# A change to a kernel

A Trainium2 kernel in raw Bass. Each change is traced through the code before it is run; then its result is given, and at the end why.

## The inputs

The reference program's inputs, by name, type and shape:

~~~text
dense_ctx: float32 [512, 16]
ids: int32 [512, 39]
tbl_0: float32 [125000, 16]
tbl_1: float32 [1000, 16]
tbl_2: float32 [1250, 16]
tbl_3: float32 [12500, 16]
tbl_4: float32 [1250, 16]
tbl_5: float32 [1000, 16]
tbl_6: float32 [125000, 16]
tbl_7: float32 [1250, 16]
tbl_8: float32 [1000, 16]
tbl_9: float32 [1000, 16]
tbl_10: float32 [1000, 16]
tbl_11: float32 [12500, 16]
tbl_12: float32 [125000, 16]
tbl_13: float32 [12500, 16]
tbl_14: float32 [1250, 16]
tbl_15: float32 [125000, 16]
tbl_16: float32 [12500, 16]
tbl_17: float32 [1250, 16]
tbl_18: float32 [1250, 16]
tbl_19: float32 [125000, 16]
tbl_20: float32 [1250, 16]
tbl_21: float32 [1250, 16]
tbl_22: float32 [12500, 16]
tbl_23: float32 [1000, 16]
tbl_24: float32 [12500, 16]
tbl_25: float32 [125000, 16]
tbl_26: float32 [1250, 16]
tbl_27: float32 [125000, 16]
tbl_28: float32 [12500, 16]
tbl_29: float32 [125000, 16]
tbl_30: float32 [125000, 16]
tbl_31: float32 [1250, 16]
tbl_32: float32 [1000, 16]
tbl_33: float32 [125000, 16]
tbl_34: float32 [1000, 16]
tbl_35: float32 [125000, 16]
tbl_36: float32 [12500, 16]
tbl_37: float32 [1250, 16]
tbl_38: float32 [12500, 16]
W_top1: float32 [272, 512]
b_top1: float32 [512]
W_top2: float32 [512, 256]
b_top2: float32 [256]
W_top3: float32 [256, 1]
L0_rec_W0: float32 [1521, 128]
L0_rec_W1: float32 [4992, 128]
~~~

## The kernel

This version passes the check below. Parts that the changes do not touch are left out, as marked.

~~~python
from contextlib import ExitStack
import concourse.bass as bass
import concourse.mybir as mybir
import numpy as np
F = 39
D = 16
B = 512
O = 128
P = 128
TILES = B // P
PARTS = 3
R = PARTS * F
PAIRS = F * (F + 1) // 2
PT = -(-PAIRS // P)
REST = PAIRS - (PT - 1) * P
REST_AT = (0, F, 2 * F)
REST_LO = 64
REST_ROWS = 96
ROWS = [P] * (PT - 1) + [REST_ROWS]
assert REST <= F and REST_AT[1] >= 32 and REST_AT[1] + REST <= REST_LO <= REST_AT[2] and REST_AT[2] + REST <= REST_ROWS
CH = 512
CB = CH // D
CPT = P // CB
CHUNKS = TILES * CPT
SUBS = CH // P
SB = P // D
GW = F + 1
STEPS = CHUNKS * PT
SPT = CPT * PT
LAG = 5
B_RING = 2
DIRECT = [[], [], [], []]
WHOLE = 2
Z_LAG = 2
Z_RING = Z_LAG + 2
LEAD = 1
RING = LAG + 2
CUTS = [[16, 32], [14, 27], [14, 27], [14, 27]]
W1_PIECES = 3
W0_AT = 2
COPY_XI = PT - 1 + LAG
TURN_XI = COPY_XI + 2
REST_XI = TURN_XI + 1
G_AT = [TURN_XI + 4 + 2 * r for r in range(CH // P)]
TURN_A = 1
REST_XT = TURN_A + 1
FILL_A = 4
LAST = STEPS - PT + G_AT[-1] + 1
SPLIT_AT = [9, 16, 23]
SPLIT_STEP = [1, 1, 2]
X_AT = [25, 26]
A_AT = 27
S2_AT = SPT - PT + G_AT[-1] + 1
S2_STEPS = [SPT - 2] * (TILES - 2) + [12]
MLP_AT = S2_AT + SPT * (TILES - 2) + 16
HID1, HID2, DC = 512, 256, 16
H1T, H2T = HID1 // P, HID2 // P
CTX_CHUNK = 6
CTX_AT = 9 * PT
CTX_ROWS = 96
XJ = 2
def direct(s):
    return s % PT in DIRECT[s // (CPT * PT)]
SPLITS = [sum(not direct(q) for q in range(s)) for s in range(STEPS)]
DIRECT_STEPS = [s for s in range(STEPS) if direct(s)]
def chunk_at(s, offset):
    i, rest = divmod(s - offset, PT)
    return i if rest == 0 and 0 <= i < CHUNKS else None
def build(nc, ids, tables, order, dense_t, w0_pair, w0_mirror, w1,
          wt1, bt1, wt2, bt2, wt3, select, ident16, ident32, out):
    f32, bf16, f32r, i32 = mybir.dt.float32, mybir.dt.bfloat16, mybir.dt.float32r, mybir.dt.int32
    ACT, ALU = mybir.ActivationFunctionType, mybir.AluOpType
    groups = [list(zip([0] + cuts, cuts + [F])) for cuts in CUTS]
    split_no = {}
    for bt in range(TILES):
        for k in range(len(groups[bt])):
            split_no[bt, k] = len(split_no)
    ctx = ExitStack()
    with ctx:
        def sb(name, shape, dt=f32):
            return ctx.enter_context(nc.sbuf_tensor(name, shape, dt))
        def bank(name):
            return ctx.enter_context(nc.psum_tensor(name, [P, 512], f32))
        def sem(name):
            return ctx.enter_context(nc.semaphore(name))
        ids_sb = sb("ids_sb", [P, TILES, F], i32)
        emb = sb("emb", [P, TILES, F * D])
        ctx_whole = emb[0:CTX_ROWS, 0:2, :].rearrange("p t c -> p (t c)")[:, 0:2 * B].rearrange("p (j c) -> p j c", j=2)
        parts = sb("parts", [P, PARTS, F * D], bf16)
        xs = sb("xs", [R, 2, P, D], bf16)
        xa = sb("xa", [P, 2, P, D])
        sel = sb("sel", [R, PT + 1, P], bf16)
        id16 = sb("id16", [P, P], bf16)
        id32 = sb("id32", [P, P])
# ... lines 95 to 97 left out
        w0p = sb("w0p", [P, PT, O])
        w0m = sb("w0m", [P, PT, O])
# ... lines 100 to 106 left out
        diag = sb("diag", [P, 2, 2, SUBS, SB, GW], f32r)
        g = sb("g", [O, 2, GW, P])
        w1_sb = sb("w1_sb", [O, F, O])
        z1 = sb("z1", [O, B])
# ... lines 111 to 113 left out
        wt1_sb = sb("wt1_sb", [P, 2, HID1])
        wt1c_sb = sb("wt1c_sb", [CTX_ROWS, HID1], f32r)
        wt2_sb = sb("wt2_sb", [P, H1T, HID2])
        wt3_sb = sb("wt3_sb", [P, H2T])
        bt1_sb = sb("bt1_sb", [P, H1T])
        bt2_sb = sb("bt2_sb", [P, H2T])
        hidden = g[:, 0, :, :].rearrange("p m b -> p (m b)")
        h1 = hidden[:, 0:H1T * B].rearrange("p (k b) -> p k b", b=B)
        h2 = hidden[:, H1T * B:(H1T + H2T) * B].rearrange("p (k b) -> p k b", b=B)
        y_sb = sb("y_sb", [1, B])
        b_bank = [bank(f"b_bank{j}") for j in range(B_RING)]
        l1_bank = [bank(f"l1_bank{j}") for j in range(2)]
        turn_bank = bank("turn_bank")
        xi_bank = bank("xi_bank")
        g_bank = bank("g_bank")
        s2_bank = bank("s2_bank")
        turn_banks = [turn_bank, xi_bank, g_bank]
        ids_in = sem("ids_in")
        consts_in = sem("consts_in")
        w0_in = sem("w0_in")
        w1_in = sem("w1_in")
        mlp_in = sem("mlp_in")
        gathered = {key: sem(f"gathered{key[0]}_{key[1]}") for key in split_no}
        ctx_zeroed = sem("ctx_zeroed")
        ctx_in = sem("ctx_in")
        ctx_rounded = sem("ctx_rounded")
        ctx_split = sem("ctx_split")
        zero_src = sem("zero_src")
        hi_cast = sem("hi_cast")
        rest1 = sem("rest1")
        mid_cast = sem("mid_cast")
        lo_cast = sem("lo_cast")
        turn_filled = [sem(f"turn_filled{k}") for k in range(3)]
        turn_taken = [sem(f"turn_taken{k}") for k in range(3)]
        chunk0_taken = sem("chunk0_taken")
        xt_hi_done = sem("xt_hi_done")
        w0_summed = sem("w0_summed")
        w0_rounded = sem("w0_rounded")
        w0_split = sem("w0_split")
        zeroed = sem("zeroed")
        ones_set = sem("ones_set")
        selected = sem("selected")
        product = sem("product")
# ... lines 157 to 185 left out
        fill = {job: (k, n) for k, jobs in enumerate(fills) for n, job in enumerate(jobs)}
        def after(sems, *job):
            k, n = fill[job]
            return sems[k], n + 1
        GATE = [0, 3 * P, B]
        MLP_MM = H1T + H2T + 1
        mlp_bank = [*b_bank, l1_bank[0], s2_bank, *b_bank]
        @block.gpsimd
        def _(pool):
            pool.wait_ge(ids_in, 16)
            for bt in range(TILES):
                for k, (lo, hi) in enumerate(groups[bt]):
                    for n in range(lo, hi):
                        nc.gpsimd.indirect_dma_start(
                            emb[:, bt, n * D:(n + 1) * D], None, tables[order[n]],
                            bass.IndirectOffsetOnAxis(ids_sb[:, bt, order[n]:order[n] + 1], 0)
                        ).then_inc(gathered[bt, k], 16)
        @block.sync
        def _(sp):
            sp.dma_start(ids_sb[:], ids).then_inc(ids_in, 16)
            sp.dma_start(sel[:], select).then_inc(consts_in, 16)
            sp.dma_start(id16[:], ident16).then_inc(consts_in, 16)
            sp.dma_start(id32[:], ident32).then_inc(consts_in, 16)
            sp.dma_start(w0p[:], w0_pair.rearrange("t p o -> p t o")).then_inc(w0_in, 16)
            sp.dma_start(w0m[:], w0_mirror.rearrange("t p o -> p t o")).then_inc(w0_in, 16)
            sp.wait_ge(zero_src, 1)
            sp.dma_start(diag[:].rearrange("p i h s b m -> p (i h s) (b m)").bitcast(f32),
                         z1[:, 0:SB * GW].unsqueeze(1).broadcast_to([P, 4 * SUBS, SB * GW])).then_inc(zeroed, 16)
            sp.dma_start(wt1_sb[:], wt1[0:2 * P, :].rearrange("(k p) h -> p k h", p=P)).then_inc(mlp_in, 16)
            sp.dma_start(wt2_sb[:], wt2.rearrange("(k p) h -> p k h", p=P)).then_inc(mlp_in, 16)
            sp.dma_start(wt3_sb[:], wt3).then_inc(mlp_in, 16)
            sp.dma_start(bt1_sb[:], bt1).then_inc(mlp_in, 16)
            sp.dma_start(bt2_sb[:], bt2).then_inc(mlp_in, 16)
            sp.wait_ge(zeroed, 16)
            sp.wait_ge(ones_set, 2)
            for i in range(CHUNKS):
                sp.wait_ge(*after(turn_taken, "xt", i, 0))
                if i >= 2:
                    sp.wait_ge(g_summed, SUBS * (i - 1))
                for b in range(SB):
                    sp.dma_start(diag[b * D:(b + 1) * D, i % 2, :, :, b, :].bitcast(f32),
                                 xt[b * D:(b + 1) * D, i % 2, :, :, :].bitcast(f32)).then_inc(diag_in[i % 2], 16)
                if i == CTX_CHUNK:
                    sp.wait_ge(ctx_zeroed, 1)
                    for lo in range(0, CTX_ROWS, 32):
                        sp.dma_start(ctx_whole[lo:lo + DC, 0, :], dense_t).then_inc(ctx_in, 16)
                        sp.dma_start(ctx_whole[lo:lo + DC, 1, :], wt1[2 * P:2 * P + DC, :]).then_inc(ctx_in, 16)
                if i < W1_PIECES:
                    m = slice(i * F // W1_PIECES, (i + 1) * F // W1_PIECES)
                    sp.dma_start(w1_sb[:, m, :], w1.rearrange("(m n) o -> n m o", n=O)[:, m, :]).then_inc(w1_in, 16)
            sp.wait_ge(y_copied, 2)
            sp.dma_start(out.rearrange("b o -> o b"), y_sb[:]).then_inc(y_out, 16)
            sp.wait_ge(y_out, 16)
        @block.scalar
        def _(act):
            def cast_hi(bt, k):
                lo, hi = (n * D for n in groups[bt][k])
                act.wait_ge(gathered[bt, k], hi - lo)
                if bt:
                    act.wait_ge(*after(turn_filled, "x", bt - 1, XJ - 1))
                nc.scalar.activation(parts[:, 0, lo:hi], emb[:, bt, lo:hi], ACT.Copy).then_inc(hi_cast, 1)
            def cast_mid(bt, k):
                lo, hi = (n * D for n in groups[bt][k])
                act.wait_ge(rest1, split_no[bt, k] + 1)
                nc.scalar.activation(parts[:, 1, lo:hi], emb[:, bt, lo:hi], ACT.Copy).then_inc(mid_cast, 1)
            def take_x(bt, k, first=0, signal=None):
                end = CB if signal else P
                act.wait_ge(*after(turn_filled, "x", bt, k))
                nc.scalar.activation(
                    xs[:, bt % 2, first:end, k * D // XJ:(k + 1) * D // XJ],
                    turn_banks[k][0:R, :].bitcast(bf16).rearrange("p (d b) -> p b d", b=P)[:, first:end, :],
                    ACT.Copy).then_inc(signal or turn_taken[k], 1)
            def take_a(i):
                bt, c = divmod(i, CPT)
                act.wait_ge(*after(turn_filled, "a", i, 0))
                k = fill["a", i, 0][0]
                nc.scalar.activation(xa[:, bt % 2, c * CB:(c + 1) * CB, :],
                                     turn_banks[k][:].rearrange("p (b d) -> p b d", d=D),
                                     ACT.Copy).then_inc(turn_taken[k], 1)
            def take_xt(i):
                act.wait_ge(*after(turn_filled, "xt", i, 0))
                if i >= 2:
                    act.wait_ge(diag_in[i % 2], 16 * SB * (i // 2))
                nc.scalar.activation(xt[:, i % 2, 0, :, 0:F],
                                     turn_bank[:, 0:SUBS * GW].rearrange("p (s m) -> p s m", m=GW)[:, :, 0:F],
                                     ACT.Copy).then_inc(xt_hi_done, 1)
            for k in range(len(groups[0])):
                cast_hi(0, k)
                cast_mid(0, k)
            act.wait_ge(w0_summed, 1)
            nc.scalar.activation(w0_hi[:], w0p[:], ACT.Copy).then_inc(w0_rounded, 1)
            take_x(0, 0, signal=chunk0_taken)
            take_a(0)
            take_x(0, 0, first=CB)
            def round_z(s):
                rows = ROWS[s % PT]
                if direct(s):
                    return
                at = SPLITS[s] % Z_RING
                act.wait_ge(product, s + 1)
                if s >= RING:
                    act.wait_ge(l1_used, s - RING + 1)
                nc.scalar.activation(z_hi[0:rows, s % RING, :], z[0:rows, at, :], ACT.Copy).then_inc(rounded, 1)
            def take_g(j):
                bt, block = divmod(j, CPT * SUBS)
                act.wait_ge(g_summed, j + 1)
                if bt >= 2 and block == 0:
                    act.wait_ge(s2_done, bt - 1)
                    act.wait_ge(z_copied, 2 * (bt - 1))
                nc.scalar.activation(g[:, bt % 2, :, block * SB:(block + 1) * SB],
                                     g_bank[:, 0:SB * GW].rearrange("p (b m) -> p m b", m=GW),
                                     ACT.Copy).then_inc(g_copied, 1)
            def take_xi(i):
                act.wait_ge(l1_used, PT * (i + 1))
                if i:
                    act.wait_ge(*after(turn_filled, "xi", i - 1, 0))
                nc.scalar.activation(xi[:], l1_bank[i % 2][:], ACT.Copy).then_inc(xi_copied, 1)
            def round_xit(i):
                act.wait_ge(*after(turn_filled, "xi", i, 0))
                if i >= 2:
                    act.wait_ge(g_summed, SUBS * (i - 1))
                nc.scalar.activation(xit_hi[:, i % 2, :], xi_bank[:], ACT.Copy).then_inc(xit_hi_done, 1)
            def relu(m, k):
                lo, hi = GATE[m:m + 2]
                if m == 0 and k == 0:
                    act.wait_ge(mlp_in, 16 * 5)
                    act.wait_ge(s2_done, TILES - 1)
                act.wait_ge(mlp_mm, MLP_MM * m + k + 1)
                h, bias, j = (h1, bt1_sb, k) if k < H1T else (h2, bt2_sb, k - H1T)
                nc.scalar.activation(h[:, j, lo:hi], mlp_bank[k][:, 0:hi - lo], ACT.Relu,
                                     bias=bias[:, j:j + 1]).then_inc(mlp_act, 1)
            for s in range(LAST):
# ... lines 318 to 333 left out
                if (i := chunk_at(s, FILL_A)) is not None and (i + 1) % CPT:
                    take_a(i + 1)
                if bt + 1 < TILES:
                    for k, at in enumerate(SPLIT_AT):
                        if v == at:
                            cast_hi(bt + 1, k)
                        if v == at + SPLIT_STEP[1]:
                            cast_mid(bt + 1, k)
                    for k, at in enumerate(X_AT):
                        if v == at:
                            take_x(bt + 1, k)
# ... lines 345 to 350 left out
        @block.vector
        def _(dve):
            def rest_hi(bt, k):
                lo, hi = (n * D for n in groups[bt][k])
                dve.wait_ge(hi_cast, split_no[bt, k] + 1)
                nc.vector.tensor_sub(emb[:, bt, lo:hi], emb[:, bt, lo:hi], parts[:, 0, lo:hi]).then_inc(rest1, 1)
            def rest_mid(bt, k):
                lo, hi = (n * D for n in groups[bt][k])
                dve.wait_ge(mid_cast, split_no[bt, k] + 1)
                if bt:
                    dve.wait_ge(*after(turn_filled, "x", bt - 1, XJ - 1))
                nc.vector.tensor_sub(parts[:, 2, lo:hi], emb[:, bt, lo:hi], parts[:, 1, lo:hi]).then_inc(lo_cast, 1)
            nc.vector.memset(z1[:, 0:SB * GW], 0.0).then_inc(zero_src, 1)
            nc.vector.memset(xt[:, :, 0, :, F:GW].bitcast(f32), 1.0).then_inc(ones_set, 1)
            nc.vector.memset(xt[:, :, 1, :, F:GW].bitcast(f32), 0.0).then_inc(ones_set, 1)
            for k in range(len(groups[0])):
                rest_hi(0, k)
                rest_mid(0, k)
            dve.wait_ge(w0_in, 32)
            nc.vector.tensor_add(w0p[:], w0p[:], w0m[:]).then_inc(w0_summed, 1)
            def take_x(first, end, signal):
                dve.wait_ge(*after(turn_filled, "x", 0, 1))
                nc.vector.tensor_copy(
                    xs[:, 0, first:end, D // XJ:D],
                    turn_banks[1][0:R, :].bitcast(bf16).rearrange("p (d b) -> p b d", b=P)[:, first:end, :]
                ).then_inc(signal, 1)
            take_x(0, CB, chunk0_taken)
            def split_w0():
                dve.wait_ge(w0_rounded, 1)
                nc.vector.tensor_sub(w0_lo[:], w0p[:], w0_hi[:].bitcast(f32)).then_inc(w0_summed, 1)
                dve.wait_ge(w0_summed, 2)
                for lo in range(0, REST_ROWS, 32):
                    w = w0_lo if lo == 32 else w0_hi
                    nc.vector.tensor_copy(w0_rest[lo:lo + 32, :], w[lo:lo + 32, PT - 1, :]).then_inc(w0_split, 1)
            def multiply(s):
                i, t = divmod(s, PT)
                bt, c = divmod(i, CPT)
                rows = ROWS[t]
                if direct(s):
                    number = s - SPLITS[s]
                    if number == 0:
                        dve.wait_ge(zeroed, 16)
                    if number >= WHOLE:
                        dve.wait_ge(l1_used, DIRECT_STEPS[number - WHOLE] + 1)
                    target = whole[number % WHOLE][0:rows, :]
                else:
                    if SPLITS[s] >= Z_RING:
                        dve.wait_ge(remainder, SPLITS[s] - Z_RING + 1)
                        dve.wait_ge(rounded, SPLITS[s] - Z_RING + 1)
                    target = z[0:rows, SPLITS[s] % Z_RING, :]
                if t == 0:
                    dve.wait_ge(*after(turn_taken, "a", i, 0))
                dve.wait_ge(selected, s + 1)
                nc.vector.tensor_tensor(target,
                                        xa[0:rows, bt % 2, c * CB:(c + 1) * CB, :].rearrange("p b d -> p (b d)"),
# ... lines 406 to 417 left out
            def rest_xit(i):
                dve.wait_ge(xit_hi_done, i + 1)
                if i >= 2:
                    dve.wait_ge(g_summed, SUBS * (i - 1))
                nc.vector.tensor_sub(xit_lo[:, i % 2, :], xi_bank[:],
                                     xit_hi[:, i % 2, :].bitcast(f32)).then_inc(turn_taken[1], 1)
            def rest_xt(i):
                dve.wait_ge(xt_hi_done, i + 1)
                if i >= 2:
                    dve.wait_ge(diag_in[i % 2], 16 * SB * (i // 2))
                nc.vector.tensor_sub(xt[:, i % 2, 1, :, 0:F],
                                     turn_bank[:, 0:SUBS * GW].rearrange("p (s m) -> p s m", m=GW)[:, :, 0:F],
                                     xt[:, i % 2, 0, :, 0:F].bitcast(f32)).then_inc(turn_taken[0], 1)
            def copy_z(bt):
                cols = slice(bt * P, (bt + 1) * P)
                dve.wait_ge(g_copied, CPT * SUBS * (bt + 1))
                nc.vector.tensor_copy(z1[:, cols], g[:, bt % 2, F, :]).then_inc(z_copied, 1)
                dve.wait_ge(s2_done, bt + 1)
                nc.vector.tensor_copy(z2[:, cols], s2_bank[:, 0:P]).then_inc(z_copied, 1)
            for s in range(LAST):
# ... lines 438 to 444 left out
                if s == CTX_AT + 1:
                    dve.wait_ge(ctx_rounded, 2)
                    for j, (part, lo) in enumerate([(dt_sb, 32), (wt1c_sb, 64)]):
                        nc.vector.tensor_sub(part[lo:lo + 32, :], ctx_whole[lo:lo + 32, j, :],
                                             part[lo:lo + 32, :].bitcast(f32)).then_inc(ctx_split, 1)
                if s == W0_AT:
                    split_w0()
# ... lines 452 to 456 left out
                    rest_xt(i)
                if bt + 1 < TILES:
                    for k, at in enumerate(SPLIT_AT):
                        if v == at + SPLIT_STEP[0]:
                            rest_hi(bt + 1, k)
                        if v == at + SPLIT_STEP[2]:
                            rest_mid(bt + 1, k)
                tile, k = divmod(s - S2_AT, SPT)
                if 0 <= tile < TILES - 1 and k == S2_STEPS[tile]:
                    copy_z(tile)
            copy_z(TILES - 1)
            for m in range(2):
                lo, hi = GATE[m:m + 2]
                dve.wait_ge(mlp_mm, MLP_MM * (m + 1))
                nc.vector.tensor_copy(y_sb[:, lo:hi], l1_bank[1][0:1, lo:hi]).then_inc(y_copied, 1)
        @block.tensor
        def _(pe):
            def turn_free(*job):
                k, n = fill[job]
                if n:
                    pe.wait_ge(turn_taken[k], n)
            def turn_x(bt, k):
                turn_free("x", bt, k)
                if k == 0:
                    pe.wait_ge(lo_cast, split_no[bt, len(groups[bt]) - 1] + 1)
                bank16 = turn_banks[k][:, :].bitcast(bf16)
                for j in range(D // XJ):
                    last = nc.tensor.transpose(bank16[0:R, j * P:(j + 1) * P],
                                               parts[:, :, :].rearrange("p k (m d) -> p (k m) d", d=D)[:, :, k * D // XJ + j],
                                               id16[:])
                last.then_inc(turn_filled[fill["x", bt, k][0]], 1)
            def features_there(i):
                bt, c = divmod(i, CPT)
                if i == 0:
                    pe.wait_ge(chunk0_taken, XJ)
                elif c == 0 or i == 1:
                    for k in range(XJ):
                        pe.wait_ge(*after(turn_taken, "x", bt, k))
            def columns(bt, c):
                return xs[:, bt % 2, c * CB:(c + 1) * CB, :].rearrange("p b d -> p (b d)")
            def fill_a(i):
                turn_free("a", i, 0)
                features_there(i)
                k = fill["a", i, 0][0]
                nc.tensor.matmul(turn_banks[k][:], sel[:, PT, :], columns(i // CPT, i % CPT),
                                 start=True, stop=True).then_inc(turn_filled[k], 1)
# ... lines 503 to 542 left out
            def turn_xi(i):
                pe.wait_ge(xi_copied, i + 1)
                turn_free("xi", i, 0)
                for r in range(SUBS):
                    last = nc.tensor.transpose(xi_bank[:, r * P:(r + 1) * P], xi[:, r * P:(r + 1) * P], id32[:])
                last.then_inc(turn_filled[fill["xi", i, 0][0]], 1)
            def g_block(j):
                i, r = divmod(j, SUBS)
                if r == 0:
                    pe.wait_ge(*after(turn_taken, "xi", i, 0))
                    pe.wait_ge(diag_in[i % 2], 16 * SB * (i // 2 + 1))
                if j:
                    pe.wait_ge(g_copied, j)
                x_hi, x_lo = (diag[:, i % 2, h, r, :, :].rearrange("p b m -> p (b m)") for h in range(2))
                y_hi, y_lo = (w[:, i % 2, r * P:(r + 1) * P] for w in (xit_hi, xit_lo))
                o = g_bank[:, 0:SB * GW]
                nc.tensor.matmul(o, y_hi, x_hi, start=True, stop=False)
                nc.tensor.matmul(o, y_hi, x_lo, start=False, stop=False)
                nc.tensor.matmul(o, y_lo, x_hi, start=False, stop=True).then_inc(g_summed, 1)
            def layer2(bt, first, end):
                if first == end:
                    return
                if first == 0:
                    if bt == 0:
                        pe.wait_ge(w1_in, 16 * W1_PIECES)
                    pe.wait_ge(g_copied, CPT * SUBS * (bt + 1))
                    if bt:
                        pe.wait_ge(z_copied, 2 * bt)
                for m in range(first, end):
                    last = nc.tensor.matmul(s2_bank[:, 0:P], w1_sb[:, order[m], :], g[:, bt % 2, m, :],
                                            start=m == 0, stop=m == F - 1)
                if end == F:
                    last.then_inc(s2_done, 1)
            def mlp1(m, k, first=True, second=True):
                lo, hi = GATE[m:m + 2]
# ... lines 578 to 588 left out
            def mlp2(m, k):
                lo, hi = GATE[m:m + 2]
                for kk in range(H1T):
                    if k == 0:
                        pe.wait_ge(mlp_act, (H1T + H2T) * m + kk + 1)
                    last = nc.tensor.matmul(mlp_bank[H1T + k][:, 0:hi - lo], wt2_sb[:, kk, k * P:(k + 1) * P],
                                            h1[:, kk, lo:hi], start=kk == 0, stop=kk == H1T - 1)
                last.then_inc(mlp_mm, 1)
            def mlp3(m):
                lo, hi = GATE[m:m + 2]
                if m:
                    pe.wait_ge(y_copied, 1)
                for k in range(H2T):
                    pe.wait_ge(mlp_act, (H1T + H2T) * m + H1T + k + 1)
                    last = nc.tensor.matmul(l1_bank[1][0:1, lo:hi], wt3_sb[:, k:k + 1], h2[:, k, lo:hi],
                                            start=k == 0, stop=k == H2T - 1)
                last.then_inc(mlp_mm, 1)
            pe.wait_ge(consts_in, 48)
            for k in range(XJ):
                turn_x(0, k)
            fill_a(0)
# ... lines 610 to 682 left out
        for at in REST_AT:
# ... lines 684 to 686 left out
def _selections(pairs):
    s = np.zeros((R, PT + 1, P), np.float32)
    for t in range(PT + 1):
        for p in range(P):
            m = pairs[t, p, 1] if t < PT else p % F
            if m >= 0:
                s[m::F, t, p] = 1.0
    return s
def kernel(**inputs):
# ... lines 696 to 699 left out
    rows = [a[f"tbl_{f}"].shape[0] for f in range(F)]
    order = sorted(range(F), key=lambda f: rows[f])
    pairs = _pairs()
    w0 = a["L0_rec_W0"]
    w0_pair = np.zeros((PT, P, O), w0.dtype)
    w0_mirror = np.zeros((PT, P, O), w0.dtype)
    for t, p in zip(*np.nonzero(pairs[:, :, 1] >= 0)):
        n, m = (order[x] for x in pairs[t, p])
        w0_pair[t, p] = w0[n * F + m]
        if n != m:
            w0_mirror[t, p] = w0[m * F + n]
    arrays = {
        "ids": np.ascontiguousarray(a["ids"].reshape(TILES, P, F).transpose(1, 0, 2)),
        "dense_t": np.ascontiguousarray(a["dense_ctx"].T),
        "w0_pair": w0_pair,
# ... lines 715 to 718 left out
        "wt2": a["W_top2"],
        "bt2": np.ascontiguousarray(a["b_top2"].reshape(H2T, P).T),
        "wt3": np.ascontiguousarray(a["W_top3"].reshape(H2T, P).T),
        "select": _selections(pairs).astype(ml_dtypes.bfloat16),
        "ident16": np.eye(P, dtype=ml_dtypes.bfloat16),
        "ident32": np.eye(P, dtype=np.float32),
    }
    arrays.update({f"tbl_{f}": a[f"tbl_{f}"] for f in range(F)})
    nc = bacc.Bacc("TRN2", target_bir_lowering=False, num_devices=1)
    aps = {k: nc.dram_tensor(k, v.shape, mybir.dt.from_np(v.dtype), kind="ExternalInput").ap()
           for k, v in arrays.items()}
    tables = [aps.pop(f"tbl_{f}") for f in range(F)]
    out = nc.dram_tensor("y", (B, 1), mybir.dt.float32, kind="ExternalOutput").ap()
    build(nc, tables=tables, order=order, out=out, **aps)
    return run_bass_kernel_spmd(nc, [arrays], core_ids=[0]).results[0]["y"]
~~~

## The check

Each version is built for the chip and then run in the instruction-level simulator with its race detector on. The run must end, and the outputs must be finite and agree with the reference within bounds. A version can fail by a data race, a semaphore race, a deadlock, NaN or inf, wrong values, a read of memory that it has not written, or a refusal by the build. The simulator fills memory that was never written with NaN and refuses most reads of bytes that still belong to an earlier tile.

## Change 1, to the kernel above

~~~diff
--- before.py
+++ after.py
@@ -35,7 +35,16 @@
 Z_RING = Z_LAG + 2
 LEAD = 1
 RING = LAG + 2
-CUTS = [[16, 32], [14, 27], [14, 27], [14, 27]]
+LOOK_P = 125
+LOOK_MAX = 1250
+LOOKS = [19, 19, 6, 6]
+LOOK_SPLIT = 9
+IDS_GROUP = 4
+CUTS = [[19, 34], [27, 34], [24, 32], [22, 30]]
+MATCH_RING = 4
+EARLY = 4
+NEXT_AT = [0, 17, 47]
+NEXT_STEPS = [20, 32, 29]
 W1_PIECES = 3
 W0_AT = 2
 COPY_XI = PT - 1 + LAG
@@ -46,8 +55,8 @@
 REST_XT = TURN_A + 1
 FILL_A = 4
 LAST = STEPS - PT + G_AT[-1] + 1
+EMBED_AT = [3, SPT + 2]
 SPLIT_AT = [9, 16, 23]
-SPLIT_STEP = [1, 1, 2]
 X_AT = [25, 26]
 A_AT = 27
 S2_AT = SPT - PT + G_AT[-1] + 1
@@ -66,11 +75,35 @@
 def chunk_at(s, offset):
     i, rest = divmod(s - offset, PT)
     return i if rest == 0 and 0 <= i < CHUNKS else None
-def build(nc, ids, tables, order, dense_t, w0_pair, w0_mirror, w1,
+def release(bt, number):
+    if bt == 0:
+        return 0
+    if bt == 1:
+        return number - EARLY + 1
+    return NEXT_AT[bt - 1] + number * NEXT_STEPS[bt - 1] // (F - LOOKS[bt])
+def build(nc, ids, row_numbers, small_tables, tables, order, dense_t, w0_pair, w0_mirror, w1,
           wt1, bt1, wt2, bt2, wt3, select, ident16, ident32, out):
     f32, bf16, f32r, i32 = mybir.dt.float32, mybir.dt.bfloat16, mybir.dt.float32r, mybir.dt.int32
     ACT, ALU = mybir.ActivationFunctionType, mybir.AluOpType
+    rows_of = [tables[f].shape[0] for f in order]
+    small = sum(n <= LOOK_MAX for n in rows_of)
+    blocks_of = [n // LOOK_P for n in rows_of[:small]]
+    classes = []
+    for n in range(small):
+        if classes and blocks_of[n] == blocks_of[classes[-1][0]]:
+            classes[-1] = (classes[-1][0], n + 1)
+        else:
+            classes.append((n, n + 1))
+    class_blocks = [blocks_of[lo] for lo, hi in classes]
+    assert LOOKS[0] == LOOKS[1] == small and LOOKS[2] == LOOKS[3] <= classes[0][1]
+    look_banks = [(0, LOOK_SPLIT), (LOOK_SPLIT, small)]
+    ids_groups = [[(lo, min(lo + IDS_GROUP, n)) for lo in range(0, n, IDS_GROUP)] for n in LOOKS]
+    ids_before = [sum(len(g) for g in ids_groups[:bt]) for bt in range(TILES + 1)]
     groups = [list(zip([0] + cuts, cuts + [F])) for cuts in CUTS]
+    looks = [(0, *classes[0]), (0, *classes[1]), (2, 0, LOOKS[2])]
+    look_class = [0, 1, 0]
+    look_blocks = [class_blocks[k] for k in look_class]
+    first_match = [sum(look_blocks[:j]) for j in range(len(looks) + 1)]
     split_no = {}
     for bt in range(TILES):
         for k in range(len(groups[bt])):
@@ -84,9 +117,10 @@
         def sem(name):
             return ctx.enter_context(nc.semaphore(name))
         ids_sb = sb("ids_sb", [P, TILES, F], i32)
-        emb = sb("emb", [P, TILES, F * D])
-        ctx_whole = emb[0:CTX_ROWS, 0:2, :].rearrange("p t c -> p (t c)")[:, 0:2 * B].rearrange("p (j c) -> p j c", j=2)
-        parts = sb("parts", [P, PARTS, F * D], bf16)
+        feat = sb("feat", [P, 2, PARTS, F * D])
+        feat_top = feat[:, :, :, :].rearrange("p s k c -> p s (k c)").bitcast(bf16).rearrange(
+            "p s (k m d h) -> p s k m d h", k=PARTS, d=D, h=2)
+        ctx_whole = feat[0:CTX_ROWS, 1, 1:3, :].rearrange("p k c -> p (k c)")[:, 0:2 * B].rearrange("p (j c) -> p j c", j=2)
         xs = sb("xs", [R, 2, P, D], bf16)
         xa = sb("xa", [P, 2, P, D])
         sel = sb("sel", [R, PT + 1, P], bf16)
@@ -121,14 +155,53 @@
         h1 = hidden[:, 0:H1T * B].rearrange("p (k b) -> p k b", b=B)
         h2 = hidden[:, H1T * B:(H1T + H2T) * B].rearrange("p (k b) -> p k b", b=B)
         y_sb = sb("y_sb", [1, B])
+        numbers = sb("numbers", [LOOK_P, sum(class_blocks)])
+        g_mem = g[:, :, :, :].rearrange("p s m b -> p (s m b)")
+        homes = [[g_mem, 2 * GW * P], [xa[:, :, :, :].rearrange("p k b d -> p (k b d)"), 2 * P * D],
+                 [w1_sb[:, :, :].rearrange("p m o -> p (m o)"), F * O], [z[:, :, :].rearrange("p k c -> p (k c)"), Z_RING * CH],
+                 [wt1_sb[:, :, :].rearrange("p k h -> p (k h)"), 2 * HID1], [wt2_sb[:, :, :].rearrange("p k h -> p (k h)"), H1T * HID2]]
+        def lodge(size):
+            home = next(h for h in homes if h[1] >= size)
+            mem = home[0][:, 0:size]
+            home[0], home[1] = home[0][:, size:], home[1] - size
+            return mem
+        table, table_top = [], []
+        for (lo, hi), c in zip(classes, class_blocks):
+            mem = lodge(PARTS * (hi - lo) * c * D)[0:LOOK_P]
+            table.append(mem.rearrange("p (k c) -> p k c", k=PARTS))
+            table_top.append(mem.bitcast(bf16).rearrange("p (k n c d h) -> p k n c d h", k=PARTS, n=hi - lo, d=D, h=2))
+        mem = lodge(2 * TILES * F)
+        ids_f = mem.rearrange("p (h c) -> p h c", h=2)
+        ids_top = mem.bitcast(bf16).rearrange("p (h t f w) -> p h t f w", h=2, t=TILES, w=2)
+        ids16 = []
+        for t, lo, hi in looks:
+            ids16.append(lodge(2 * (hi - lo) * P // 2)[0:LOOK_P].bitcast(mybir.dt.int16).rearrange(
+                "p (t n b) -> p t n b", t=2, b=P))
+        one_hot_mem = {k: [lodge((looks[k][2] - looks[k][1]) * P) for c in range(MATCH_RING)] for k in (1, 0)}
+        one_hot_mem[2] = one_hot_mem[0]
+        one_hot = [[mem[0:LOOK_P, 0:(hi - lo) * P].bitcast(bf16).rearrange("p (t n b) -> p t n b", t=2, b=P)
+                    for mem in one_hot_mem[k]] for k, (t, lo, hi) in enumerate(looks)]
         b_bank = [bank(f"b_bank{j}") for j in range(B_RING)]
         l1_bank = [bank(f"l1_bank{j}") for j in range(2)]
         turn_bank = bank("turn_bank")
         xi_bank = bank("xi_bank")
         g_bank = bank("g_bank")
         s2_bank = bank("s2_bank")
-        turn_banks = [turn_bank, xi_bank, g_bank]
+        turn_banks = [turn_bank, xi_bank, l1_bank[1]]
+        ids_banks = [*l1_bank, turn_bank, xi_bank, g_bank]
+        looked_banks = [b_bank, l1_bank, [g_bank], [s2_bank]]
         ids_in = sem("ids_in")
+        turner_in = sem("turner_in")
+        numbers_in = sem("numbers_in")
+        table_in = [sem(f"table_in{k}") for k in range(len(classes))]
+        table_rest = sem("table_rest")
+        ids_cast = sem("ids_cast")
+        ids_rest = sem("ids_rest")
+        ids_turned = sem("ids_turned")
+        ids_taken = sem("ids_taken")
+        matched = sem("matched")
+        looked_up = sem("looked_up")
+        embedded = sem("embedded")
         consts_in = sem("consts_in")
         w0_in = sem("w0_in")
         w1_in = sem("w1_in")
@@ -139,10 +212,8 @@
         ctx_rounded = sem("ctx_rounded")
         ctx_split = sem("ctx_split")
         zero_src = sem("zero_src")
-        hi_cast = sem("hi_cast")
         rest1 = sem("rest1")
-        mid_cast = sem("mid_cast")
-        lo_cast = sem("lo_cast")
+        rest2 = sem("rest2")
         turn_filled = [sem(f"turn_filled{k}") for k in range(3)]
         turn_taken = [sem(f"turn_taken{k}") for k in range(3)]
         chunk0_taken = sem("chunk0_taken")
@@ -195,28 +266,28 @@
             pool.wait_ge(ids_in, 16)
             for bt in range(TILES):
                 for k, (lo, hi) in enumerate(groups[bt]):
-                    for n in range(lo, hi):
+                    for n in range(max(lo, LOOKS[bt]), hi):
+                        number = n - LOOKS[bt]
+                        if bt == 1 and number == 0:
+                            pool.wait_ge(looked_up, first_match[2])
+                        if (step := release(bt, number)) > 0:
+                            pool.wait_ge(product, step)
                         nc.gpsimd.indirect_dma_start(
-                            emb[:, bt, n * D:(n + 1) * D], None, tables[order[n]],
+                            feat[:, bt % 2, 0, n * D:(n + 1) * D], None, tables[order[n]],
                             bass.IndirectOffsetOnAxis(ids_sb[:, bt, order[n]:order[n] + 1], 0)
                         ).then_inc(gathered[bt, k], 16)
         @block.sync
         def _(sp):
             sp.dma_start(ids_sb[:], ids).then_inc(ids_in, 16)
+            sp.dma_start(id16[:], ident16).then_inc(turner_in, 16)
+            sp.dma_start(numbers[:], row_numbers).then_inc(numbers_in, 16)
+            for k in range(len(classes)):
+                sp.dma_start(table[k][:, 0, :], small_tables[k]).then_inc(table_in[k], 16)
+            sp.dma_start(id32[:], ident32).then_inc(consts_in, 16)
             sp.dma_start(sel[:], select).then_inc(consts_in, 16)
-            sp.dma_start(id16[:], ident16).then_inc(consts_in, 16)
-            sp.dma_start(id32[:], ident32).then_inc(consts_in, 16)
             sp.dma_start(w0p[:], w0_pair.rearrange("t p o -> p t o")).then_inc(w0_in, 16)
             sp.dma_start(w0m[:], w0_mirror.rearrange("t p o -> p t o")).then_inc(w0_in, 16)
-            sp.wait_ge(zero_src, 1)
-            sp.dma_start(diag[:].rearrange("p i h s b m -> p (i h s) (b m)").bitcast(f32),
-                         z1[:, 0:SB * GW].unsqueeze(1).broadcast_to([P, 4 * SUBS, SB * GW])).then_inc(zeroed, 16)
-            sp.dma_start(wt1_sb[:], wt1[0:2 * P, :].rearrange("(k p) h -> p k h", p=P)).then_inc(mlp_in, 16)
-            sp.dma_start(wt2_sb[:], wt2.rearrange("(k p) h -> p k h", p=P)).then_inc(mlp_in, 16)
-            sp.dma_start(wt3_sb[:], wt3).then_inc(mlp_in, 16)
-            sp.dma_start(bt1_sb[:], bt1).then_inc(mlp_in, 16)
-            sp.dma_start(bt2_sb[:], bt2).then_inc(mlp_in, 16)
-            sp.wait_ge(zeroed, 16)
+            sp.wait_ge(zeroed, 4)
             sp.wait_ge(ones_set, 2)
             for i in range(CHUNKS):
                 sp.wait_ge(*after(turn_taken, "xt", i, 0))
@@ -231,23 +302,21 @@
                         sp.dma_start(ctx_whole[lo:lo + DC, 0, :], dense_t).then_inc(ctx_in, 16)
                         sp.dma_start(ctx_whole[lo:lo + DC, 1, :], wt1[2 * P:2 * P + DC, :]).then_inc(ctx_in, 16)
                 if i < W1_PIECES:
+                    if i == 0:
+                        sp.wait_ge(looked_up, first_match[-1])
                     m = slice(i * F // W1_PIECES, (i + 1) * F // W1_PIECES)
                     sp.dma_start(w1_sb[:, m, :], w1.rearrange("(m n) o -> n m o", n=O)[:, m, :]).then_inc(w1_in, 16)
+                if i == W1_PIECES:
+                    sp.dma_start(wt1_sb[:], wt1[0:2 * P, :].rearrange("(k p) h -> p k h", p=P)).then_inc(mlp_in, 16)
+                    sp.dma_start(wt2_sb[:], wt2.rearrange("(k p) h -> p k h", p=P)).then_inc(mlp_in, 16)
+                    sp.dma_start(wt3_sb[:], wt3).then_inc(mlp_in, 16)
+                    sp.dma_start(bt1_sb[:], bt1).then_inc(mlp_in, 16)
+                    sp.dma_start(bt2_sb[:], bt2).then_inc(mlp_in, 16)
             sp.wait_ge(y_copied, 2)
             sp.dma_start(out.rearrange("b o -> o b"), y_sb[:]).then_inc(y_out, 16)
             sp.wait_ge(y_out, 16)
         @block.scalar
         def _(act):
-            def cast_hi(bt, k):
-                lo, hi = (n * D for n in groups[bt][k])
-                act.wait_ge(gathered[bt, k], hi - lo)
-                if bt:
-                    act.wait_ge(*after(turn_filled, "x", bt - 1, XJ - 1))
-                nc.scalar.activation(parts[:, 0, lo:hi], emb[:, bt, lo:hi], ACT.Copy).then_inc(hi_cast, 1)
-            def cast_mid(bt, k):
-                lo, hi = (n * D for n in groups[bt][k])
-                act.wait_ge(rest1, split_no[bt, k] + 1)
-                nc.scalar.activation(parts[:, 1, lo:hi], emb[:, bt, lo:hi], ACT.Copy).then_inc(mid_cast, 1)
             def take_x(bt, k, first=0, signal=None):
                 end = CB if signal else P
                 act.wait_ge(*after(turn_filled, "x", bt, k))
@@ -269,9 +338,24 @@
                 nc.scalar.activation(xt[:, i % 2, 0, :, 0:F],
                                      turn_bank[:, 0:SUBS * GW].rearrange("p (s m) -> p s m", m=GW)[:, :, 0:F],
                                      ACT.Copy).then_inc(xt_hi_done, 1)
-            for k in range(len(groups[0])):
-                cast_hi(0, k)
-                cast_mid(0, k)
+            def take_ids(t):
+                for j, (lo, hi) in enumerate(ids_groups[t]):
+                    act.wait_ge(ids_turned, ids_before[t] + j + 1)
+                    k = next(k for k, look in enumerate(looks) if look[0] <= t < look[0] + 2 and look[1] <= lo < look[2])
+                    nc.scalar.activation(ids16[k][:, t - looks[k][0], lo - looks[k][1]:hi - looks[k][1], :],
+                                         ids_banks[j][0:LOOK_P, 0:(hi - lo) * P].rearrange("p (n b) -> p n b", b=P),
+                                         ACT.Copy).then_inc(ids_taken, 1)
+            act.wait_ge(ids_in, 16)
+            nc.scalar.activation(ids_f[:, 0, :], ids_sb[:, :, :].rearrange("p t f -> p (t f)"),
+                                 ACT.Copy).then_inc(ids_cast, 1)
+            for t in range(TILES):
+                take_ids(t)
+            act.wait_ge(zero_src, 1)
+            for i in range(2):
+                for h in range(2):
+                    nc.scalar.activation(diag[:, i, h, :, :, :].rearrange("p s b m -> p s (b m)"),
+                                         z1[:, 0:SB * GW].unsqueeze(1).broadcast_to([P, SUBS, SB * GW]),
+                                         ACT.Copy).then_inc(zeroed, 1)
             act.wait_ge(w0_summed, 1)
             nc.scalar.activation(w0_hi[:], w0p[:], ACT.Copy).then_inc(w0_rounded, 1)
             take_x(0, 0, signal=chunk0_taken)
@@ -334,11 +418,6 @@
                 if (i := chunk_at(s, FILL_A)) is not None and (i + 1) % CPT:
                     take_a(i + 1)
                 if bt + 1 < TILES:
-                    for k, at in enumerate(SPLIT_AT):
-                        if v == at:
-                            cast_hi(bt + 1, k)
-                        if v == at + SPLIT_STEP[1]:
-                            cast_mid(bt + 1, k)
                     for k, at in enumerate(X_AT):
                         if v == at:
                             take_x(bt + 1, k)
@@ -351,23 +430,78 @@
         @block.vector
         def _(dve):
             def rest_hi(bt, k):
-                lo, hi = (n * D for n in groups[bt][k])
-                dve.wait_ge(hi_cast, split_no[bt, k] + 1)
-                nc.vector.tensor_sub(emb[:, bt, lo:hi], emb[:, bt, lo:hi], parts[:, 0, lo:hi]).then_inc(rest1, 1)
+                lo, hi = groups[bt][k]
+                cols = slice(lo * D, hi * D)
+                if lo < LOOKS[bt]:
+                    dve.wait_ge(embedded, 2 * min(bt + 1, 2) + max(bt - 1, 0))
+                if hi > LOOKS[bt]:
+                    dve.wait_ge(gathered[bt, k], 16 * (hi - max(lo, LOOKS[bt])))
+                if bt >= 2:
+                    dve.wait_ge(*after(turn_filled, "x", bt - 2, XJ - 1))
+                if bt == TILES - 1 and k == 0:
+                    dve.wait_ge(ctx_split, 2)
+                top = feat_top[:, bt % 2, 0, lo:hi, :, 1].rearrange("p m d -> p (m d)")
+                nc.vector.tensor_sub(feat[:, bt % 2, 1, cols], feat[:, bt % 2, 0, cols], top).then_inc(rest1, 1)
             def rest_mid(bt, k):
-                lo, hi = (n * D for n in groups[bt][k])
-                dve.wait_ge(mid_cast, split_no[bt, k] + 1)
-                if bt:
-                    dve.wait_ge(*after(turn_filled, "x", bt - 1, XJ - 1))
-                nc.vector.tensor_sub(parts[:, 2, lo:hi], emb[:, bt, lo:hi], parts[:, 1, lo:hi]).then_inc(lo_cast, 1)
+                lo, hi = groups[bt][k]
+                cols = slice(lo * D, hi * D)
+                dve.wait_ge(rest1, split_no[bt, k] + 1)
+                top = feat_top[:, bt % 2, 1, lo:hi, :, 1].rearrange("p m d -> p (m d)")
+                nc.vector.tensor_sub(feat[:, bt % 2, 2, cols], feat[:, bt % 2, 1, cols], top).then_inc(rest2, 1)
             nc.vector.memset(z1[:, 0:SB * GW], 0.0).then_inc(zero_src, 1)
             nc.vector.memset(xt[:, :, 0, :, F:GW].bitcast(f32), 1.0).then_inc(ones_set, 1)
             nc.vector.memset(xt[:, :, 1, :, F:GW].bitcast(f32), 0.0).then_inc(ones_set, 1)
+            def match(k):
+                t, lo, hi = looks[k]
+                need = ids_before[t + 1] + next(j for j, g in enumerate(ids_groups[t + 1]) if g[1] >= hi) + 1
+                first_number = sum(class_blocks[:look_class[k]])
+                for c in range(look_blocks[k]):
+                    if c == 0:
+                        dve.wait_ge(ids_taken, need)
+                    if k == 2 and c == 0:
+                        dve.wait_ge(looked_up, first_match[1])
+                    if c >= MATCH_RING:
+                        dve.wait_ge(looked_up, first_match[k] + c - MATCH_RING + 1)
+                    nc.vector.tensor_scalar(one_hot[k][c % MATCH_RING].rearrange("p t n b -> p (t n b)"),
+                                            ids16[k].rearrange("p t n b -> p (t n b)"),
+                                            numbers[:, first_number + c:first_number + c + 1], None,
+                                            ALU.is_equal).then_inc(matched, 1)
+            def split_table(k):
+                dve.wait_ge(table_in[k], 16)
+                for part in range(PARTS - 1):
+                    if part:
+                        dve.wait_ge(table_rest, 2 * k + 1)
+                    top = table_top[k][:, part, :, :, :, 1].rearrange("p n c d -> p (n c d)")
+                    nc.vector.tensor_sub(table[k][:, part + 1, :], table[k][:, part, :], top).then_inc(table_rest, 1)
+            def embed(t):
+                if t < 2:
+                    dve.wait_ge(looked_up, first_match[2])
+                    banks = look_banks
+                else:
+                    dve.wait_ge(looked_up, first_match[3])
+                    banks = [(0, LOOKS[t])]
+                    dve.wait_ge(*after(turn_filled, "x", t - 2, XJ - 1))
+                for bank, (lo, hi) in enumerate(banks):
+                    nc.vector.reduce_sum(
+                        feat[:, t % 2, 0, lo * D:hi * D].rearrange("p (n d) -> p n d", d=D),
+                        looked_banks[t][bank][:, 0:(hi - lo) * PARTS * D].rearrange("p (n k d) -> p n d k", k=PARTS, d=D),
+                        mybir.AxisListType.X).then_inc(embedded, 1)
+            dve.wait_ge(ids_cast, 1)
+            nc.vector.tensor_sub(ids_f[:, 1, :], ids_f[:, 0, :],
+                                 ids_top[:, 0, :, :, 1].rearrange("p t f -> p (t f)")).then_inc(ids_rest, 1)
+            split_table(0)
+            dve.wait_ge(numbers_in, 16)
+            match(0)
+            split_table(1)
+            match(1)
+            dve.wait_ge(w0_in, 32)
+            nc.vector.tensor_add(w0p[:], w0p[:], w0m[:]).then_inc(w0_summed, 1)
+            match(2)
+            embed(0)
+            embed(1)
             for k in range(len(groups[0])):
                 rest_hi(0, k)
                 rest_mid(0, k)
-            dve.wait_ge(w0_in, 32)
-            nc.vector.tensor_add(w0p[:], w0p[:], w0m[:]).then_inc(w0_summed, 1)
             def take_x(first, end, signal):
                 dve.wait_ge(*after(turn_filled, "x", 0, 1))
                 nc.vector.tensor_copy(
@@ -389,7 +523,7 @@
                 if direct(s):
                     number = s - SPLITS[s]
                     if number == 0:
-                        dve.wait_ge(zeroed, 16)
+                        dve.wait_ge(zeroed, 4)
                     if number >= WHOLE:
                         dve.wait_ge(l1_used, DIRECT_STEPS[number - WHOLE] + 1)
                     target = whole[number % WHOLE][0:rows, :]
@@ -457,10 +591,13 @@
                     rest_xt(i)
                 if bt + 1 < TILES:
                     for k, at in enumerate(SPLIT_AT):
-                        if v == at + SPLIT_STEP[0]:
+                        if v == at:
                             rest_hi(bt + 1, k)
-                        if v == at + SPLIT_STEP[2]:
+                        if v == at + 1:
                             rest_mid(bt + 1, k)
+                for t, at in zip((2, 3), EMBED_AT):
+                    if s == at:
+                        embed(t)
                 tile, k = divmod(s - S2_AT, SPT)
                 if 0 <= tile < TILES - 1 and k == S2_STEPS[tile]:
                     copy_z(tile)
@@ -471,6 +608,32 @@
                 nc.vector.tensor_copy(y_sb[:, lo:hi], l1_bank[1][0:1, lo:hi]).then_inc(y_copied, 1)
         @block.tensor
         def _(pe):
+            def turn_ids(t):
+                for j, (lo, hi) in enumerate(ids_groups[t]):
+                    if t:
+                        pe.wait_ge(ids_taken, ids_before[t - 1] + j + 1)
+                    for n in range(lo, hi):
+                        for h in range(2):
+                            last = nc.tensor.matmul(ids_banks[j][0:LOOK_P, (n - lo) * P:(n - lo + 1) * P],
+                                                    ids_top[:, h, t, order[n]:order[n] + 1, 1].broadcast_to([P, LOOK_P]),
+                                                    id16[:], start=h == 0, stop=h == 1)
+                    last.then_inc(ids_turned, 1)
+            def look_up(k):
+                t0, lo, hi = looks[k]
+                for c in range(look_blocks[k]):
+                    pe.wait_ge(matched, first_match[k] + c + 1)
+                    for t in range(t0, t0 + 2):
+                        banks = look_banks if t < 2 else [(0, LOOKS[t])]
+                        for n in range(lo, hi):
+                            bank = next(j for j, b in enumerate(banks) if b[0] <= n < b[1])
+                            at = (n - banks[bank][0]) * PARTS * D
+                            last = nc.tensor.matmul(looked_banks[t][bank][:, at:at + PARTS * D],
+                                                    one_hot[k][c % MATCH_RING][:, t - t0, n - lo, :],
+                                                    table_top[look_class[k]][:, :, n - lo, c, :, 1],
+                                                    start=(t, bank) not in opened,
+                                                    stop=c == look_blocks[k] - 1 and n == banks[bank][1] - 1)
+                            opened.add((t, bank))
+                    last.then_inc(looked_up, 1)
             def turn_free(*job):
                 k, n = fill[job]
                 if n:
@@ -478,11 +641,11 @@
             def turn_x(bt, k):
                 turn_free("x", bt, k)
                 if k == 0:
-                    pe.wait_ge(lo_cast, split_no[bt, len(groups[bt]) - 1] + 1)
+                    pe.wait_ge(rest2, split_no[bt, len(groups[bt]) - 1] + 1)
                 bank16 = turn_banks[k][:, :].bitcast(bf16)
                 for j in range(D // XJ):
                     last = nc.tensor.transpose(bank16[0:R, j * P:(j + 1) * P],
-                                               parts[:, :, :].rearrange("p k (m d) -> p (k m) d", d=D)[:, :, k * D // XJ + j],
+                                               feat_top[:, bt % 2, :, :, k * D // XJ + j, 1].rearrange("p k m -> p (k m)"),
                                                id16[:])
                 last.then_inc(turn_filled[fill["x", bt, k][0]], 1)
             def features_there(i):
@@ -553,6 +716,8 @@
                     pe.wait_ge(diag_in[i % 2], 16 * SB * (i // 2 + 1))
                 if j:
                     pe.wait_ge(g_copied, j)
+                else:
+                    pe.wait_ge(embedded, 5)
                 x_hi, x_lo = (diag[:, i % 2, h, r, :, :].rearrange("p b m -> p (b m)") for h in range(2))
                 y_hi, y_lo = (w[:, i % 2, r * P:(r + 1) * P] for w in (xit_hi, xit_lo))
                 o = g_bank[:, 0:SB * GW]
@@ -565,6 +730,7 @@
                 if first == 0:
                     if bt == 0:
                         pe.wait_ge(w1_in, 16 * W1_PIECES)
+                        pe.wait_ge(embedded, 6)
                     pe.wait_ge(g_copied, CPT * SUBS * (bt + 1))
                     if bt:
                         pe.wait_ge(z_copied, 2 * bt)
@@ -603,7 +769,18 @@
                     last = nc.tensor.matmul(l1_bank[1][0:1, lo:hi], wt3_sb[:, k:k + 1], h2[:, k, lo:hi],
                                             start=k == 0, stop=k == H2T - 1)
                 last.then_inc(mlp_mm, 1)
-            pe.wait_ge(consts_in, 48)
+            opened = set()
+            pe.wait_ge(turner_in, 16)
+            pe.wait_ge(ids_rest, 1)
+            for t in range(TILES):
+                turn_ids(t)
+            pe.wait_ge(table_rest, 2)
+            pe.wait_ge(ids_taken, ids_before[TILES])
+            look_up(0)
+            pe.wait_ge(table_rest, 4)
+            look_up(1)
+            look_up(2)
+            pe.wait_ge(consts_in, 32)
             for k in range(XJ):
                 turn_x(0, k)
             fill_a(0)
@@ -708,6 +885,9 @@
         w0_pair[t, p] = w0[n * F + m]
         if n != m:
             w0_mirror[t, p] = w0[m * F + n]
+    small = [n for n in sorted(rows) if n <= LOOK_MAX]
+    assert all(n % LOOK_P == 0 for n in small)
+    blocks = sorted({n // LOOK_P for n in small})
     arrays = {
         "ids": np.ascontiguousarray(a["ids"].reshape(TILES, P, F).transpose(1, 0, 2)),
         "dense_t": np.ascontiguousarray(a["dense_ctx"].T),
@@ -719,15 +899,20 @@
         "wt2": a["W_top2"],
         "bt2": np.ascontiguousarray(a["b_top2"].reshape(H2T, P).T),
         "wt3": np.ascontiguousarray(a["W_top3"].reshape(H2T, P).T),
+        "row_numbers": np.concatenate([np.arange(LOOK_P * c, dtype=np.float32).reshape(LOOK_P, c) for c in blocks], axis=1),
         "select": _selections(pairs).astype(ml_dtypes.bfloat16),
         "ident16": np.eye(P, dtype=ml_dtypes.bfloat16),
         "ident32": np.eye(P, dtype=np.float32),
     }
+    for k, c in enumerate(blocks):
+        arrays[f"small_{k}"] = np.concatenate([a[f"tbl_{f}"].reshape(LOOK_P, c * D) for f in order
+                                               if rows[f] == LOOK_P * c], axis=1)
     arrays.update({f"tbl_{f}": a[f"tbl_{f}"] for f in range(F)})
     nc = bacc.Bacc("TRN2", target_bir_lowering=False, num_devices=1)
     aps = {k: nc.dram_tensor(k, v.shape, mybir.dt.from_np(v.dtype), kind="ExternalInput").ap()
            for k, v in arrays.items()}
     tables = [aps.pop(f"tbl_{f}") for f in range(F)]
+    small_tables = [aps.pop(f"small_{k}") for k in range(len(blocks))]
     out = nc.dram_tensor("y", (B, 1), mybir.dt.float32, kind="ExternalOutput").ap()
-    build(nc, tables=tables, order=order, out=out, **aps)
+    build(nc, tables=tables, small_tables=small_tables, order=order, out=out, **aps)
     return run_bass_kernel_spmd(nc, [arrays], core_ids=[0]).results[0]["y"]
~~~

### Trace

1. Hunks in order.
- Constants: `CUTS`, `LOOKS`, `NEXT_AT`, `EMBED_AT` are set; `SPLIT_STEP` is gone.
- `release` and the new arguments add classes, look banks, ids groups and `first_match`.
- `emb` and `parts` become `feat` [P,2,3,624] fp32; `ctx_whole` moves to slot 1, parts 1 and 2.
- `lodge` places tables, ids and one-hots inside g, xa, w1_sb, z, wt1_sb and wt2_sb; `turn_banks[2]` becomes `l1_bank[1]`.
- New semaphores arrive; `hi_cast`, `mid_cast`, `lo_cast` go and `rest2` comes.
- Pool: fewer gathers, throttled by `product`.
- SP: load order changes, w1 and wt loads are later, the zero DMA is gone.
- ACT: casts go; ids cast, `take_ids` and diag zeroing come.
- DVE: truncation splits, `match`, `split_table`, `embed`.
- PE: `turn_ids`, `look_up`, two `embedded` waits, consts wait 32.
- Host: `row_numbers` and `small_k` arrays.

2. Sizes. PAIRS=780, PT=7, CPT=4, SPT=28, STEPS=112, CHUNKS=16. `feat` takes 2*3*624*4=14976 bytes; emb plus parts took 9984+3744=13728. Growth is 1248 bytes plus `numbers`, which is small. Lodged tiles take no new space. Their exact places need table row counts. `next(...)` would raise if nothing fitted, and a four-feature ids group crossing a class edge would slice past `ids16[k]`. Neither is decided here.

3. ids path. ACT casts ids to fp32 and DVE subtracts the upper 16 bits. Does truncation lose bits? Looked-up ids are below 1250, 11 bits; the top keeps 8 and the rest at most 3, so both bf16 halves are exact. The matmul of a broadcast [128,125] with the identity gives id[b] on each of 125 partitions. Five groups for t=0 use five banks, 4*128=512 columns each. `ids_before`=[0,5,10,12,14]. For t=1, j=0 PE waits ids_taken 1; t=2, j=0 waits 6; t=3, j=1 waits 12. Each is exactly the previous use of that bank. Each h=0 clears the bank's bits, but neighbouring columns are finished, so their data stay.

4. Look-up accumulation. Bank pieces are 9*48=432 and 10*48=480 columns, inside 512. Only the first matmul into (t,bank) has start. Do the other features add stale data? The Trainium skill's PSUM page says start clears the whole bank's bits over the written quadrants and a later matmul overwrites where the bit is clear. Disjoint columns with all 128 output rows satisfy this. `l1_bank` and `g_bank` held ids, but PE waits ids_taken 14 before `look_up(0)`. Ordered.

5. Match ring. c=0..3 need no reuse wait; c=4 waits looked_up first_match[k]+1; the last c waits for the use four back. `match(2)` shares memory with look 0 and waits `first_match[1]`. Its ids need is 12+2=14. PE needs table_rest 2 then 4, and DVE does both `split_table(0)` and `split_table(1)` before the matching look. Beyond `ids_taken` and `numbers_in`, `match(0)` depends only on PE `look_up(0)`, whose inputs are already produced. No cycle.
Row numbering: partition p, column c holds p*blocks+c, and `reshape(LOOK_P, c*D)` puts the same row there. Consistent. The moving operand is k,d in 48 columns; `embed` reads "(n k d)" as n d k and sums k, restoring the row.

6. Lodged memory against its owners. xa: `take_a(0)` follows fill_a(0), issued by PE after `look_up(2)`. PE matmuls complete in program order per the Trainium skill's TensorE page. z: multiply(0) waits for that "a". w1: SP waits `looked_up, first_match[-1]`. wt1 and wt2 are written at i=3, after it on the same queue, and that wait also covers DVE's writes through `matched`. g: first `take_g` comes after `g_summed`. All ordered.

7. Embed banks. `embed(0)` and `embed(1)` read b_bank and l1_bank after first_match[2]; PE meanwhile writes g_bank and s2_bank. Could fill_a(0) hit `l1_bank[1]` early? It waits `chunk0_taken`, behind turn_x, rest2 and the DVE queue after `embed(1)`. Any later jobs on bank 2 would sit in the left-out fills; not judged. embedded goes 2, 4, 5 (s=3), 6 (s=30). g_block(0) waits 5 around s=17; layer2(0) waits 6 around s=45. Closed by those waits.

8. Gathers. Group (0,0) ends at 19, so no gather and no wait; (0,1) waits 15*16, its full total. Tile 1: number 4 needs product 1, number 19 needs 16. rest_hi at v=9 needs number 7, product 4; v=16 needs number 14, product 11; v=23 needs 16. Tile 2: numbers 17, 25, 32 need 33, 41, 48 against s=37, 44, 51. Tile 3: 15, 23, 32 need 60, 67, 75 against 65, 72, 79. No deadlock.
Slot reuse: tile 2 starts at product 17, long after turn_x(0); tile 3 at 47, after tile 1's "a", which follows turn_x(1). `embed(2)` writes columns 0:96 and gathers begin at column 96. `embed` itself waits turn_filled "x".

9. Splits. rest_hi waits embedded or gathered and, for bt>=2, the x fill of bt-2. rest_mid waits rest1 at split_no+1, so the same-engine RAW has a semaphore. turn_x waits rest2 of the last group. Truncating three times 8 bits covers 24 bits. (k m) merges, as 39*32=1248 equals the k stride.

10. ctx alias. The memset behind `ctx_zeroed` is in left-out lines. Its new hazard is PE's read of slot 1 in turn_x(1). Any place after step 28 is ordered through the "a" wait of tile 1, and SP's copy comes at chunk 6, about s=44. At the other end rest_hi(3,0) at s=65 waits ctx_split 2, incremented at s=64. Closed on the printed side.

11. Zeroing and constants. diag is written by four ACT copies, zeroed 4, awaited by SP; z1's zeros come through `zero_src`. consts_in now has two DMAs and waits 32; id16 has `turner_in`. Operands: ACT PSUM read to int16 SBUF, DVE fp32 [P,1] scalar, inputs all starting at partition 0. No narrow write to PSUM is added.

12. Weighing. No fault stands. The riskiest new accesses are the lodged one-hots under w1 and z, closed by `sp.wait_ge(looked_up, first_match[-1])` and by multiply's "a" wait. Residual doubt lies in the table rows, the fills on `l1_bank[1]` and the ctx memset. A pass is forecast.

Verdict before the run: it passes the check (chance of passing: 79 in 100).

### Result

The version passed the check. It also gave the right result on a Trainium2 chip.

## Why change 1 passed

A near version failed with a data race:

~~~text
RaceCondition: Single-core race (core 0)
WRITE(feat) without proper synchronization with prior op READ(feat) which is DVE instruction #211, but this WRITE is only synchronized with DVE instructions through #210.
Prior Instruction I-1975 : DVE TensorTensor wait:S[ctx_rounded]>=2 out=[dt.float32r@dt_sb_set+16384:[[512, 32], [1, 512]]] in=[dt.float32@feat_set+122304:[[3744, 32], [1, 512]], dt.float32@dt_sb_set+16384:[[512, 32], [1, 512]]] op=AluOpType.subtract  update:S[ctx_split]++1
[cut]
~~~

From that version to this one:

~~~diff
--- before.py
+++ after.py
@@ -188,6 +188,6 @@
         g_bank = bank("g_bank")
         s2_bank = bank("s2_bank")
-        turn_banks = [turn_bank, xi_bank, g_bank]
-        ids_banks = [*l1_bank, *turn_banks]
+        turn_banks = [turn_bank, xi_bank, l1_bank[1]]
+        ids_banks = [*l1_bank, turn_bank, xi_bank, g_bank]
         looked_banks = [b_bank, l1_bank, [g_bank], [s2_bank]]
         ids_in = sem("ids_in")
@@ -439,4 +439,6 @@
                 if bt >= 2:
                     dve.wait_ge(*after(turn_filled, "x", bt - 2, XJ - 1))
+                if bt == TILES - 1 and k == 0:
+                    dve.wait_ge(ctx_split, 2)
                 top = feat_top[:, bt % 2, 0, lo:hi, :, 1].rearrange("p m d -> p (m d)")
                 nc.vector.tensor_sub(feat[:, bt % 2, 1, cols], feat[:, bt % 2, 0, cols], top).then_inc(rest1, 1)
~~~

The easiest place to break is slot 1 of `feat`. `ctx_whole` now lies in `feat[0:CTX_ROWS, 1, 1:3, :]`, and tile 3 (`bt % 2` = 1) splits into the same parts. In the kernel before change 1 `ctx_whole` lay in `emb` slots 0 and 1, while tile 3's `rest_hi` wrote `emb[:, 3, ...]`, so separate memory protected it.

The near version's message names the read I-1975, `in=[dt.float32@feat_set+122304...]`. That is 32*3744 + 1872 + 624: partition 32, slot 1, part 1, 512 columns, the `dt_sb` subtraction. The writer is not named; likely it is `rest_hi(3, 0)`, which writes columns 0:352 of that part. Nothing in its other waits reached DVE #211; DVE was synchronized only through #210.

`dve.wait_ge(ctx_split, 2)` under `bt == TILES - 1 and k == 0` closes this. Both subtractions increment `ctx_split`, and the later writes of tile 3 follow that wait on the same queue. The other hunk moves the third turn bank from `g_bank` to `l1_bank[1]`; it does not touch `feat`.

The rule is the message's: the checker wants proper synchronization, here a semaphore wait, even for a write after a read on one engine. The Trainium skill's VectorE page measures stale data for read-after-write without a semaphore; it does not say that this write-after-read order fails. The near version on a chip: not run.

The trace in hindsight. The forecast was right. Step 10 decided it: `rest_hi(3,0)` waits `ctx_split` 2, which is the near version's missing wait. Step 12 nevertheless named the lodged one-hots as riskiest.

Step 3 is false in "4*128=512 columns each": the fifth group for t=0 is (16, 19), so 3*128=384 columns.

Left-out lines or table rows not worked through carried the doubts in steps 2 (table rows), 7 (fills on `l1_bank[1]`) and 10 (the memset behind `ctx_zeroed`). The pass settles that the build accepted the places and that the checker found these accesses ordered.

To carry over. When a buffer is cut from one slot per tile to two and another view aliases it, list each later tile's writes against the alias's last readers, same-engine readers included, and find the wait or explicit drain that covers each of them.
